# A change to a kernel

A Trainium2 kernel in raw Bass. Each change is traced through the code before it is run; then its result is given, and at the end why.

## The inputs

From the reference program:

~~~python
kernel_name = 'mk_sandwich_d1_jaxref_r8_614a85'
_drawn_inputs = setup_inputs
def setup_inputs(seed: int=0):
    np.random.seed(seed)
    _w = jnp.asarray
    def _L0_attn_setup():
        import jax, jax.numpy as jnp
        import numpy as np
        DIM = 128
        key = jax.random.key(seed)
        kx, kw = jax.random.split(key)
        x = jax.random.normal(kx, (4, 256, DIM), dtype=jnp.float32)
        W_qkv = jax.random.normal(kw, (3 * DIM, DIM), dtype=jnp.float32) * DIM ** (-0.5)
        return {'x': x, 'W_qkv': W_qkv}
    _L0_attn_in = _L0_attn_setup()
    def _L0_ffn_setup():
        import jax, jax.numpy as jnp
        import numpy as np
        D_IN, D_HID = (128, 512)
        def _ternary(key, shape):
            return jax.random.randint(key, shape, -1, 2).astype(jnp.float32)
        def _tlin(x, w, s):
            return jnp.einsum('bsi,oi->bso', x, w) * s
        key = jax.random.key(seed)
        ks = jax.random.split(key, 12)
        inv = lambda fan: 1.0 / np.sqrt(fan).astype(np.float32)
        return {'x': jax.random.normal(ks[0], (4, 256, D_IN), dtype=jnp.float32), 'w1_w': _ternary(ks[1], (D_HID, D_IN)), 'w1_s': jax.random.uniform(ks[2], (D_HID,), dtype=jnp.float32) * inv(D_IN), 'w2_w': _ternary(ks[3], (D_HID, D_IN)), 'w2_s': jax.random.uniform(ks[4], (D_HID,), dtype=jnp.float32) * inv(D_IN), 'h1_w': _ternary(ks[5], (D_HID, D_HID)), 'h1_s': jax.random.uniform(ks[6], (D_HID,), dtype=jnp.float32) * inv(D_HID), 'h2_w': _ternary(ks[7], (D_HID, D_HID)), 'h2_s': jax.random.uniform(ks[8], (D_HID,), dtype=jnp.float32) * inv(D_HID), 'w3_w': _ternary(ks[9], (D_IN, D_HID)), 'w3_s': jax.random.uniform(ks[10], (D_IN,), dtype=jnp.float32) * inv(D_HID)}
    _L0_ffn_in = _L0_ffn_setup()
    _d = {'L0_attn_x': _L0_attn_in['x'], 'L0_attn_W_qkv': _L0_attn_in['W_qkv'], 'L0_ffn_w1_w': _L0_ffn_in['w1_w'], 'L0_ffn_w1_s': _L0_ffn_in['w1_s'], 'L0_ffn_w2_w': _L0_ffn_in['w2_w'], 'L0_ffn_w2_s': _L0_ffn_in['w2_s'], 'L0_ffn_h1_w': _L0_ffn_in['h1_w'], 'L0_ffn_h1_s': _L0_ffn_in['h1_s'], 'L0_ffn_h2_w': _L0_ffn_in['h2_w'], 'L0_ffn_h2_s': _L0_ffn_in['h2_s'], 'L0_ffn_w3_w': _L0_ffn_in['w3_w'], 'L0_ffn_w3_s': _L0_ffn_in['w3_s']}
    _x0 = _d['L0_attn_x']
    _d['L0_attn_x'] = jax.random.normal(jax.random.fold_in(jax.random.key(seed), 1), (8, 256, 128), dtype=_x0.dtype)
    del _x0
    return _d
def setup_inputs(seed=0):
    import zlib
    import numpy as np
    out = dict(_drawn_inputs(seed))
    spreads = {}
    factors = {}
    for name, (base, spread) in spreads.items():
        noise = np.random.default_rng([zlib.crc32(name.encode()), seed]).standard_normal(out[name].shape)
        drawn = base * np.exp(spread * noise) if base else spread * noise
        out[name] = jnp.asarray(drawn.astype(out[name].dtype))
    for name, factor in factors.items():
        out[name] = (out[name] * factor).astype(out[name].dtype)
    return out
~~~

## The kernel

This version passes the check below. Parts that the changes do not touch are left out, as marked.

~~~python
from contextlib import ExitStack
import numpy as np
import concourse.bass as bass
from concourse import mybir
P = 128
BATCHES, SEQ, D = 8, 256, 128
HID = 512
TILES = BATCHES * SEQ // P
KT = HID // P
EPS = 1e-5
SCALE = float(D) ** -0.5
SIZES = (2, 4, 4, 4, 2)
BLOCKS = len(SIZES)
LAST = BLOCKS - 1
TB = max(SIZES)
TOK = TB * P
T0 = [sum(SIZES[:b]) for b in range(BLOCKS + 1)]
G0 = [t // 2 for t in T0]
def width(b):
    return SIZES[b] * P
def tiles(b):
    return slice(T0[b], T0[b + 1])
def batches(b):
    return range(SIZES[b] // 2)
S_W1, S_W2, S_H1, S_H2, S_W3 = 0, KT, 2 * KT, 3 * KT, 4 * KT
N_SCALES = 4 * KT + 1
def sandwich_kernel(nc, x, w_attn, w12, h1, h2, w3, scales, out):
    f32, f32r = mybir.dt.float32, mybir.dt.float32r
    ACT, ALU = mybir.ActivationFunctionType, mybir.AluOpType
    AX = mybir.AxisListType.X
# ... lines 31 to 33 left out
    with ctx:
        def sb(name, shape, dt=f32):
            return ctx.enter_context(nc.sbuf_tensor(name, shape, dt))
        def bank(name):
            return ctx.enter_context(nc.psum_tensor(name, [P, 512], f32))
        def sem(name):
            return ctx.enter_context(nc.semaphore(name))
        LN_X, LN_O, LN_X1, LN_Y = range(4)
        LOW_PARTS = ((0, 3), (3, 6))
        wa_raw = sb("wa_raw", [P, 3 * D])
        rstd = sb("rstd", [P, 4, TILES])
# ... lines 45 to 57 left out
        w3_scaled = sb("w3_scaled", [P, KT * D])
        xs = sb("xs", [P, TILES, D])
        x1 = sb("x1", [P, TILES, D])
        outs = sb("outs", [P, TILES, D])
        xn2 = sb("xn2", [P, TB, D])
        y_n = sb("y_n", [P, TB, D])
        yT = sb("yT", [P, TOK])
        low_bits = sb("low_bits", [P, 2 * HID], mybir.dt.bfloat16)
        F = [bank(f"F{i}") for i in range(4)]
        A = [bank(f"A{i}") for i in range(4)]
        class Lane:
            pass
        def attention_buffers(n):
            b = Lane()
            b.xn, b.probs = sb(f"xn_{n}", [P, TB, D]), sb(f"probs_{n}", [P, TB, SEQ])
            b.xT, b.gT, b.v = sb(f"xT_{n}", [P, TOK]), sb(f"gT_{n}", [P, TOK]), sb(f"v_{n}", [P, TOK])
            b.pT = sb(f"pT_{n}", [P, 2, TOK])
            return b
        half = TOK // 2
        borrowed, odd, even = Lane(), attention_buffers("odd"), attention_buffers("even")
        low_pairs = sb("low_pairs", [P, HID], mybir.dt.bfloat16)
        warm = nc.const_aps.tensor(1.0, [P, 2 * P], mybir.dt.bfloat16)
        qk = sb("qk", [P, D])
        wv = wa_raw[:, 2 * D:3 * D]
        ident = sb("ident", [P, P])
        ones_sq, w3_diag, w3_row = sb("ones_sq", [P, P]), sb("w3_diag", [P, D]), sb("w3_row", [P, D])
        stats = sb("stats", [P, 4, TILES, 9])
        mv = sb("mv", [P, 4, TILES, 2])
        o_shift = sb("o_shift", [P, TILES])
        y_scaled = sb("y_scaled", [P, TILES])
        y_shift = sb("y_shift", [P, TILES])
        sc = sb("sc", [P, N_SCALES])
        minus_half = sb("minus_half", [P, TB])
        ones = sb("ones", [P, 1])
        low_sums = sb("low_sums", [P, 6])
        flags = sb("flags", [1, 2])
        borrowed.xn = act_full[:, 1, 0:half].rearrange("p (t d) -> p t d", d=D)
        borrowed.probs = act_full[:, 2, :].rearrange("p (t m) -> p t m", m=SEQ)
        borrowed.xT, borrowed.gT = act_full[:, 0, 0:half], act_full[:, 0, half:TOK]
        borrowed.v, borrowed.pT = act_full[:, 1, half:TOK], act_full[:, 3:4, :]
        def up_banks(b, o):
            if b < LAST:
                return F[2 * (o % 2)], F[2 * (o % 2) + 1]
            return ((A[0], A[1]), (A[3], A[2]))[o % 2]
        def gated(b):
            return act_full if b < LAST else odd.pT[:, :, :].rearrange("p g (h t) -> p (g h) t", h=2)
        def full_of(n, b):
            return gated(b) if n == 0 else act_full
        class Banks:
            def __init__(self, xT, gT, v, scores, pT, o, x2T):
                self.xT, self.gT, self.v, self.scores, self.pT, self.o, self.x2T = xT, gT, v, scores, pT, o, x2T
        first_banks = Banks(F[0], F[1], F[2], (F[3],), (F[0],), F[1], F[3])
        third_banks = Banks(F[2], F[2], A[2], (A[2], A[2]), (A[3], A[1]), A[0], A[3])
        other_banks = Banks(A[1], A[1], A[2], (A[3], A[0]), (A[3], A[1]), A[0], A[3])
        def lane(b):
            return borrowed if b == 0 else (even, odd)[b % 2]
        def banks(b):
            return {0: first_banks, 2: third_banks}.get(b, other_banks)
        x_loaded = [sem(f"x_loaded{b}") for b in range(BLOCKS)]
        wa_loaded, w12_loaded, sc_loaded = sem("wa_loaded"), sem("w12_loaded"), sem("sc_loaded")
        h1_loaded, h2_loaded, w3_loaded = sem("h1_loaded"), sem("h2_loaded"), sem("w3_loaded")
        w12_rounded, h1_rounded, h2_rounded, w3_rounded = (
            sem("w12_rounded"), sem("h1_rounded"), sem("h2_rounded"), sem("w3_rounded"))
        zeroed, ident_ready, eps_ready = sem("zeroed"), sem("ident_ready"), sem("eps_ready")
        qk_summed, qk_ready = sem("qk_summed"), sem("qk_ready")
        w3_diag_ready, w3_row_in_psum, w3_row_ready, w3_scaled_ready = (
            sem("w3_diag_ready"), sem("w3_row_in_psum"), sem("w3_row_ready"), sem("w3_scaled_ready"))
        low_by_act, low_by_dve, flags_in_psum, flags_ready = (
            sem("low_by_act"), sem("low_by_dve"), sem("flags_in_psum"), sem("flags_ready"))
        chain = sem("vector_chain")
        x1_shifted, y_centred = sem("x1_shifted"), sem("y_centred")
        var_ready = [sem(f"var_ready{i}") for i in range(4)]
        rstd_ready = [sem(f"rstd_ready{i}") for i in range(4)]
        xn_ready, xT_in_psum, gT_in_psum, v_in_psum = sem("xn_ready"), sem("xT_in_psum"), sem("gT_in_psum"), sem("v_in_psum")
        xT_by_act, gT_by_act, v_by_act, pT_by_act = sem("xT_by_act"), sem("gT_by_act"), sem("v_by_act"), sem("pT_by_act")
        xT_by_dve, gT_by_dve, v_by_dve, pT_by_dve = sem("xT_by_dve"), sem("gT_by_dve"), sem("v_by_dve"), sem("pT_by_dve")
        scores_ready, max_ready, probs_ready, sums_ready = sem("scores_ready"), sem("max_ready"), sem("probs_ready"), sem("sums_ready")
        pT_in_psum = sem("pT_in_psum")
        o_in_psum, x1_ready, xn2_ready = sem("o_in_psum"), sem("x1_ready"), sem("xn2_ready")
        x2T_in_psum, x2T_hi_ready, x2T_ready = sem("x2T_in_psum"), sem("x2T_hi_ready"), sem("x2T_ready")
        up_in_psum, silu_ready = sem("up_in_psum"), sem("silu_ready")
        h1_in_psum, h2_in_psum, yT_in_psum = sem("h1_in_psum"), sem("h2_in_psum"), sem("yT_in_psum")
        a_full = [sem(f"a{n}_full") for n in (1, 2, 3)]
        a_hi_ready = [sem(f"a{n}_hi_ready") for n in (1, 2, 3)]
        third_cast = sem("third_layer_cast")
        a_lo_pool = [sem(f"a{n}_lo_pool") for n in (1, 2, 3)]
        a_lo_dve = [sem(f"a{n}_lo_dve") for n in (1, 2, 3)]
        yT_ready, y_in_psum = sem("yT_ready"), sem("y_in_psum")
        y_shift_ready, yn_ready, fourth_yn_ready, out_ready, last_ready, out_stored, last_stored = (
            sem("y_shift_ready"), sem("yn_ready"), sem("fourth_yn_ready"), sem("out_ready"), sem("last_ready"), sem("out_stored"), sem("last_stored"))
        POOL_LO = ((0, 0, 0, 0, 0), (0, 0, 0, 0, 0), (0, 0, 0, 0, 0))
        A1, A2, A3 = range(3)
        def lo_done(n, b, o):
            on_pool = POOL_LO[n]
            if o < on_pool[b]:
                return a_lo_pool[n], sum(on_pool[:b]) + o + 1
            return a_lo_dve[n], KT * b - sum(on_pool[:b]) + o - on_pool[b] + 1
        CAST_SLICES = 1
        def hi_done(n, b, o):
            if n < A3 or b < LAST - 1:
                return a_hi_ready[n], KT * b + o + 1
            if o < CAST_SLICES:
                return third_cast, o + 1
            return a_hi_ready[A3], KT * b + o + 1 - CAST_SLICES
        LOW_ON_DVE = (0, 0, 1, 1, 1, 1)
        def low_half(n):
            if n < 1:
                raw, loaded = w12_raw[:, :], w12_loaded
            elif n < 3:
                raw, loaded = h1_raw[:, 2 * n - 2:2 * n, :].rearrange("p k o -> p (k o)"), h1_loaded
            elif n < 5:
                raw, loaded = h2_raw[:, 2 * n - 6:2 * n - 4, :].rearrange("p k o -> p (k o)"), h2_loaded
            else:
                raw, loaded = w3_raw[:, :], w3_loaded
            return raw.bitcast(mybir.dt.uint16).rearrange("p (n h) -> p n h", h=2)[:, :, 0], loaded
        XT, GT, V, PT = range(4)
        BY_DVE = ((0, 0, 0, 1, 1), (0, 0, 0, 1, 1), (0, 0, 0, 1, 1), (1, 1, 0, 1, 1, 1, 0, 1))
        BY = ((xT_by_act, xT_by_dve), (gT_by_act, gT_by_dve), (v_by_act, v_by_dve), (pT_by_act, pT_by_dve))
        def copied(kind, n):
            e = BY_DVE[kind][n]
            return BY[kind][e], sum(other == e for other in BY_DVE[kind][0:n + 1])
        def wait_copied(engine, kind, n):
            engine.wait_ge(*copied(kind, n))
        def xT_free(engine, b):
            if b > 2:
                engine.wait_ge(scores_ready, G0[b - 1])
                engine.wait_ge(v_in_psum, b - 1)
        def gT_free(engine, b):
            if b > 2:
                engine.wait_ge(scores_ready, G0[b - 1])
        def attended(engine, b):
            if b > 2:
                engine.wait_ge(o_in_psum, G0[b - 1])
        def layer_bank(n, b, o):
            if n == A1 and b == LAST and o < 2:
                return A[o]
            return F[o]
        def last_bank(t):
            return F[t]
        def a_used(n, b):
            return ((h1_in_psum, KT * b), (h2_in_psum, KT * b), (yT_in_psum, b))[n]
        block = ctx.enter_context(nc.Block())
        @block.sync
        def _(sp):
            def load_x(b):
                sp.dma_start(xs[:, tiles(b), :].rearrange("p (g j) d -> p g (j d)", j=2),
                             x_view[:, G0[b]:G0[b + 1], :]).then_inc(x_loaded[b], 16)
            def store(b):
                sp.wait_ge(out_ready, b + 1)
                sp.dma_start(out_view[:, G0[b]:G0[b + 1], :],
                             outs[:, tiles(b), :].rearrange("p (g j) d -> p g (j d)", j=2)).then_inc(out_stored, 16)
            def store_first_of_last():
                sp.wait_ge(last_ready, 1)
                sp.dma_start(out_view[:, G0[LAST], 0:D], outs[:, T0[LAST], :]).then_inc(out_stored, 16)
            load_x(0)
            sp.dma_start(wa_raw[:, :], w_attn).then_inc(wa_loaded, 16)
            load_x(1)
            sp.dma_start(sc[:, :], scales).then_inc(sc_loaded, 16)
            load_x(2)
            sp.dma_start(w12_raw[:, :], w12).then_inc(w12_loaded, 16)
            sp.dma_start(h1_raw[:, :, :], h1.rearrange("(k p) o -> p k o", p=P)).then_inc(h1_loaded, 16)
            sp.dma_start(h2_raw[:, :, :], h2.rearrange("(k p) o -> p k o", p=P)).then_inc(h2_loaded, 16)
            load_x(3)
            sp.dma_start(w3_raw[:, :], w3).then_inc(w3_loaded, 16)
            load_x(4)
            store(0)
            store(1)
            store(2)
            store(3)
            store_first_of_last()
            sp.wait_ge(out_stored, 16 * (LAST + 1))
            sp.wait_ge(last_stored, 16)
        @block.gpsimd
        def _(pool):
            nc.gpsimd.memset(ident[:, :], 0.0).then_inc(zeroed, 1)
            nc.gpsimd.memset(minus_half[:, :], -0.5).then_inc(zeroed, 1)
            nc.gpsimd.memset(ones[:, :], 1.0).then_inc(zeroed, 1)
            nc.gpsimd.memset(ones_sq[:, :], 1.0).then_inc(zeroed, 1)
            nc.gpsimd.memset(stats[:, :, :, 6:8], 0.0).then_inc(eps_ready, 1)
            nc.gpsimd.memset(stats[:, :, :, 8:9], D * EPS).then_inc(eps_ready, 1)
            pool.wait_ge(zeroed, 4)
            nc.gpsimd.affine_select(out=ident[:, :], in_=ident[:, :], compare_op=ALU.not_equal, fill=1.0, base=0,
                                    pattern=[[-1, P]], channel_multiplier=1).then_inc(ident_ready, 1)
            def round_w12():
                nc.gpsimd.dma_start(w12_hi[:, :], w12).then_inc(w12_rounded, 16)
            def round_h1():
                nc.gpsimd.dma_start(h1_hi[:, :, :], h1.rearrange("(k p) o -> p k o", p=P)).then_inc(h1_rounded, 16)
            def round_h2():
                nc.gpsimd.dma_start(h2_hi[:, :, :], h2.rearrange("(k p) o -> p k o", p=P)).then_inc(h2_rounded, 16)
            def round_w3():
                nc.gpsimd.dma_start(w3_hi[:, :], w3).then_inc(w3_rounded, 16)
            def rsqrt(ln, b):
                pool.wait_ge(var_ready[ln], b + 1)
                nc.gpsimd.tensor_tensor(rstd[:, ln, tiles(b)], mv[:, ln, tiles(b), 1], minus_half[:, 0:SIZES[b]],
                                        ALU.pow).then_inc(rstd_ready[ln], 1)
            def rsqrt_last(t):
                n = T0[LAST] + t
                pool.wait_ge(var_ready[LN_Y], LAST + t + 1)
                nc.gpsimd.tensor_tensor(rstd[:, LN_Y, n:n + 1], mv[:, LN_Y, n, 1:2], minus_half[:, 0:1],
                                        ALU.pow).then_inc(rstd_ready[LN_Y], 1)
            def lo_part(n, b, o):
                c = slice(0, width(b))
                pool.wait_ge(*hi_done(n, b, o))
                pool.wait_ge(a_full[n], KT * b + o + 1)
                nc.gpsimd.tensor_tensor(a_lo[n][:, o, c], full_of(n, b)[:, o, c], a_hi[n][:, o, c].bitcast(f32),
                                        ALU.subtract).then_inc(a_lo_pool[n], 1)
            def last_add(b):
                if b == LAST - 1:
                    pool.wait_ge(fourth_yn_ready, SIZES[b])
                else:
                    pool.wait_ge(yn_ready, T0[b + 1])
                pool.wait_ge(x1_ready, b + 1)
                nc.gpsimd.tensor_tensor(outs[:, tiles(b), :], y_n[:, 0:SIZES[b], :], x1[:, tiles(b), :], ALU.add).then_inc(out_ready, 1)
            rsqrt(LN_X, 0)
            rsqrt(LN_X, 1)
            round_w12()
            rsqrt(LN_X, 2)
            round_h1()
            round_h2()
            round_w3()
            rsqrt(LN_O, 0)
            rsqrt(LN_X1, 0)
            rsqrt(LN_O, 1)
            rsqrt(LN_X1, 1)
            rsqrt(LN_X, 3)
            rsqrt(LN_X, 4)
            rsqrt(LN_O, 2)
            rsqrt(LN_Y, 0)
            last_add(0)
            rsqrt(LN_X1, 2)
            rsqrt(LN_O, 3)
            rsqrt(LN_Y, 1)
            rsqrt(LN_X1, 3)
            last_add(1)
            rsqrt(LN_O, 4)
            rsqrt(LN_Y, 2)
            rsqrt(LN_X1, 4)
            last_add(2)
            rsqrt(LN_Y, 3)
            last_add(3)
            rsqrt_last(0)
            rsqrt_last(1)
        @block.scalar
        def _(act):
            def hi_from_psum(dst, src, ready, n, done):
                act.wait_ge(ready, n)
                nc.scalar.activation(dst, src, ACT.Copy).then_inc(done, 1)
            def exps(b, g):
                act.wait_ge(max_ready, G0[b] + g + 1)
                if b > 2:
                    act.wait_ge(pT_in_psum, G0[b - 1])
                for j in range(2):
                    t = T0[b] + 2 * g + j
                    nc.scalar.activation(lane(b).probs[:, 2 * g + j, :], banks(b).scores[g][:, j * SEQ:(j + 1) * SEQ], ACT.Exp,
                                         bias=neg_max[:, t:t + 1], accum_out=sums[:, t:t + 1]).then_inc(probs_ready, 1)
            def xT_copy(b):
                c = slice(0, width(b))
                xT_free(act, b)
                hi_from_psum(lane(b).xT[:, c], banks(b).xT[:, c], xT_in_psum, b + 1, xT_by_act)
            def gT_copy(b):
                c = slice(0, width(b))
                gT_free(act, b)
                hi_from_psum(lane(b).gT[:, c], banks(b).gT[:, c], gT_in_psum, b + 1, gT_by_act)
            def v_copy(b):
                c = slice(0, width(b))
                attended(act, b)
                hi_from_psum(lane(b).v[:, c], banks(b).v[:, c], v_in_psum, b + 1, v_by_act)
            def pT_copy(b, g):
                attended(act, b)
                hi_from_psum(lane(b).pT[:, g, :], banks(b).pT[g][:, :], pT_in_psum, G0[b] + g + 1, pT_by_act)
            def x2T_high(b):
                c = slice(0, width(b))
                if b > 0:
                    act.wait_ge(up_in_psum, KT * b)
                hi_from_psum(x2T_hi[:, c], banks(b).x2T[:, c], x2T_in_psum, b + 1, x2T_hi_ready)
            def silu(b, o):
                c = slice(0, width(b))
                act.wait_ge(up_in_psum, KT * b + o + 1)
                if KT * b + o >= 2:
                    act.wait_ge(a_full[A1], KT * b + o - 1)
                if b == 0 and o == 0:
                    act.wait_ge(sc_loaded, 16)
                nc.scalar.activation(silu1[:, o % 2, c], up_banks(b, o)[0][:, c], ACT.Silu,
                                     scale=sc[:, S_W1 + o:S_W1 + o + 1]).then_inc(silu_ready, 1)
            def gelu(n, b, o):
                c = slice(0, width(b))
                s = (S_H1, S_H2)[n - 1] + o
                act.wait_ge((h1_in_psum, h2_in_psum)[n - 1], KT * b + o + 1)
                if n == A2 and b == LAST:
                    act.wait_ge(*lo_done(A3, b - 1, o))
                else:
                    act.wait_ge(*lo_done(n - 1, b, o))
                nc.scalar.activation(act_full[:, o, c], layer_bank(n - 1, b, o)[:, c], ACT.Gelu, scale=sc[:, s:s + 1]).then_inc(a_full[n], 1)
            def gelu_high(n, b, o):
                c = slice(0, width(b))
                s = (S_H1, S_H2)[n - 1] + o
                act.wait_ge((h1_in_psum, h2_in_psum)[n - 1], KT * b + o + 1)
                if b > 0:
                    act.wait_ge(*a_used(n, b))
                nc.scalar.activation(a_hi[n][:, o, c], layer_bank(n - 1, b, o)[:, c], ACT.Gelu, scale=sc[:, s:s + 1]).then_inc(a_hi_ready[n], 1)
            def scaled_yT(b):
                c = slice(0, width(b))
                act.wait_ge(yT_in_psum, b + 1)
                if b > 0:
                    act.wait_ge(y_in_psum, b)
                nc.scalar.activation(yT[:, c], A[2][:, c], ACT.Copy, scale=sc[:, S_W3:S_W3 + 1]).then_inc(yT_ready, 1)
            def y_normalised(b):
                act.wait_ge(y_shift_ready, b + 1)
                if b > 0:
                    act.wait_ge(out_ready, b)
                for t in range(SIZES[b]):
                    n = T0[b] + t
                    nc.scalar.activation(y_n[:, t, :], A[2][:, t * D:(t + 1) * D], ACT.Identity,
                                         bias=y_shift[:, n:n + 1], scale=rstd[:, LN_Y, n:n + 1]).then_inc(yn_ready, 1)
            def low_sum(n):
                half_words, loaded = low_half(n)
                act.wait_ge(loaded, 16)
                before = sum(not dve_has for dve_has in LOW_ON_DVE[0:n])
                if before > 0:
                    act.wait_ge(low_by_act, before)
                columns = KT * D if n == 5 else 2 * HID
                nc.scalar.activation(low_bits[:, 0:columns], half_words, ACT.Copy,
                                     accum_out=low_sums[:, n:n + 1]).then_inc(low_by_act, 1)
            def qk_copy():
                act.wait_ge(qk_summed, 1)
                nc.scalar.activation(qk[:, :], F[3][:, 0:D], ACT.Copy, scale=SCALE).then_inc(qk_ready, 1)
            def w3_diagonal():
                act.wait_ge(sc_loaded, 16)
                act.wait_ge(ident_ready, 1)
                nc.scalar.activation(w3_diag[:, :], ident[:, :], ACT.Copy, scale=sc[:, S_W3:S_W3 + 1]).then_inc(w3_diag_ready, 1)
            def w3_row_copy():
                act.wait_ge(w3_row_in_psum, 1)
                nc.scalar.activation(w3_row[:, :], A[3][:, 0:D], ACT.Copy).then_inc(w3_row_ready, 1)
            def store_second_of_last():
                act.wait_ge(last_ready, 2)
                act.dma_start(out_view[:, G0[LAST], D:2 * D], outs[:, T0[LAST] + 1, :]).then_inc(last_stored, 16)
            qk_copy()
            xT_copy(0)
# ... lines 396 to 526 left out
        def _(dve):
            links = [0]
            def link(ins):
                links[0] += 1
                ins.then_inc(chain, 1)
                dve.wait_ge(chain, links[0])
            def lo_from(dst, full, hi, hi_sem, n, done):
                dve.wait_ge(hi_sem, n)
                nc.vector.tensor_tensor(dst, full, hi.bitcast(f32), ALU.subtract).then_inc(done, 1)
            def statistics(b, ln, tile):
                written = []
                def aggregate(t):
                    dve.wait_ge(chain, written[t])
                    return nc.vector.bn_aggr(mv[:, ln, T0[b] + t, :], stats[:, ln, T0[b] + t, :])
                for t in range(SIZES[b]):
                    nc.vector.bn_stats(stats[:, ln, T0[b] + t, 0:6], tile(t)).then_inc(chain, 1)
                    links[0] += 1
                    written.append(links[0])
# ... lines 545 to 549 left out
            def normalise(b, ln, src, dst, done):
                dve.wait_ge(rstd_ready[ln], b + 1)
                for t in range(SIZES[b]):
                    n = T0[b] + t
                    nc.vector.tensor_scalar(dst[:, t, :], src[:, n, :], mv[:, ln, n, 0:1], rstd[:, ln, n:n + 1],
                                            ALU.subtract, ALU.mult).then_inc(done, 1)
            def x_statistics(b):
                dve.wait_ge(x_loaded[b], 16)
                if b == 0:
                    dve.wait_ge(eps_ready, 2)
                statistics(b, LN_X, lambda t: xs[:, T0[b] + t, :])
            def x_normalised(b):
                if b > 2:
                    dve.wait_ge(xT_in_psum, b - 1)
                normalise(b, LN_X, xs, lane(b).xn, xn_ready)
            def copy_from_psum(dst, src, ready, n, done):
                dve.wait_ge(ready, n)
                nc.vector.tensor_copy(dst, src).then_inc(done, 1)
            def xT_copy(b):
                c = slice(0, width(b))
                xT_free(dve, b)
                copy_from_psum(lane(b).xT[:, c], banks(b).xT[:, c], xT_in_psum, b + 1, xT_by_dve)
            def gT_copy(b):
                c = slice(0, width(b))
                gT_free(dve, b)
                copy_from_psum(lane(b).gT[:, c], banks(b).gT[:, c], gT_in_psum, b + 1, gT_by_dve)
            def v_copy(b):
                c = slice(0, width(b))
                attended(dve, b)
                copy_from_psum(lane(b).v[:, c], banks(b).v[:, c], v_in_psum, b + 1, v_by_dve)
            def pT_copy(b, g):
                attended(dve, b)
                copy_from_psum(lane(b).pT[:, g, :], banks(b).pT[g][:, :], pT_in_psum, G0[b] + g + 1, pT_by_dve)
            def maxima(b, g):
                t = T0[b] + 2 * g
                dve.wait_ge(scores_ready, G0[b] + g + 1)
                nc.vector.tensor_reduce(neg_max[:, t:t + 2], banks(b).scores[g][:, :].rearrange("p (j m) -> p j m", j=2),
                                        AX, ALU.max, negate=True).then_inc(max_ready, 1)
            def squared_sums(b):
                dve.wait_ge(probs_ready, T0[b + 1])
                s = sums[:, tiles(b)]
                nc.vector.scalar_tensor_tensor(stats[:, LN_O, tiles(b), 8], s, D * EPS, s, ALU.mult, ALU.mult).then_inc(sums_ready, 1)
            def attention_out(b):
                dve.wait_ge(o_in_psum, G0[b + 1])
                dve.wait_ge(sums_ready, b + 1)
                statistics(b, LN_O, lambda t: banks(b).o[:, t * D:(t + 1) * D])
            def x1_block(b):
                dve.wait_ge(rstd_ready[LN_O], b + 1)
                for t in range(SIZES[b]):
                    n = T0[b] + t
                    last = nc.vector.scalar_tensor_tensor(x1[:, n, :], banks(b).o[:, t * D:(t + 1) * D], rstd[:, LN_O, n:n + 1],
                                                          xs[:, n, :], ALU.mult, ALU.add)
                last.then_inc(x1_ready, 1)
                nc.vector.tensor_tensor(o_shift[:, tiles(b)], mv[:, LN_O, tiles(b), 0], rstd[:, LN_O, tiles(b)], ALU.mult)
                dve.wait_ge(x1_ready, b + 1)
                statistics(b, LN_X1, lambda t: x1[:, T0[b] + t, :])
            def x1_normalised(b):
                if b > 0:
                    dve.wait_ge(x2T_in_psum, b)
                normalise(b, LN_X1, x1, xn2, xn2_ready)
            def x2T_low(b):
                c = slice(0, width(b))
                lo_from(x2T_lo[:, c], banks(b).x2T[:, c], x2T_hi[:, c], x2T_hi_ready, b + 1, x2T_ready)
            def gate(b, o):
                c = slice(0, width(b))
                dve.wait_ge(silu_ready, KT * b + o + 1)
                if b == LAST:
                    attended(dve, LAST + 1)
                elif b > 0:
                    dve.wait_ge(*lo_done(A3, b - 1, o))
                nc.vector.scalar_tensor_tensor(gated(b)[:, o, c], up_banks(b, o)[1][:, c], sc[:, S_W2 + o:S_W2 + o + 1],
                                               silu1[:, o % 2, c], ALU.mult, ALU.mult).then_inc(a_full[A1], 1)
            def high(n, b, o):
                c = slice(0, width(b))
                if b > 0 and o == 0:
                    dve.wait_ge(*a_used(n, b))
                dve.wait_ge(a_full[n], KT * b + o + 1)
                nc.vector.tensor_copy(a_hi[n][:, o, c], full_of(n, b)[:, o, c]).then_inc(hi_done(n, b, o)[0], 1)
            def low(n, b, o):
                c = slice(0, width(b))
                dve.wait_ge(a_full[n], KT * b + o + 1)
                lo_from(a_lo[n][:, o, c], full_of(n, b)[:, o, c], a_hi[n][:, o, c], *hi_done(n, b, o), a_lo_dve[n])
            def y_statistics(b):
                dve.wait_ge(y_in_psum, b + 1)
                statistics(b, LN_Y, lambda t: A[2][:, t * D:(t + 1) * D])
            def y_shifts(b):
                dve.wait_ge(rstd_ready[LN_Y], b + 1)
                link(nc.vector.tensor_tensor(y_scaled[:, tiles(b)], mv[:, LN_Y, tiles(b), 0], rstd[:, LN_Y, tiles(b)], ALU.mult))
                nc.vector.scalar_tensor_tensor(y_shift[:, tiles(b)], y_scaled[:, tiles(b)], -1.0, o_shift[:, tiles(b)],
                                               ALU.mult, ALU.subtract).then_inc(y_shift_ready, 1)
            def shift_x1(b):
                for t in range(T0[b], T0[b + 1]):
                    nc.vector.tensor_scalar(x1[:, t, :], x1[:, t, :], o_shift[:, t:t + 1], None, ALU.subtract).then_inc(x1_shifted, 1)
            def w3_scale():
                dve.wait_ge(w3_loaded, 16)
                dve.wait_ge(w3_row_ready, 1)
                nc.vector.tensor_tensor(w3_scaled[:, :].rearrange("p (k d) -> p k d", d=D), w3_raw[:, :].rearrange("p (k d) -> p k d", d=D),
                                        w3_row[:, :].unsqueeze(1).to_broadcast([P, KT, D]), ALU.mult).then_inc(w3_scaled_ready, 1)
            def y_normalised(b):
                dve.wait_ge(y_shift_ready, b + 1)
                dve.wait_ge(out_ready, b)
                for t in range(SIZES[b]):
                    n = T0[b] + t
                    nc.vector.tensor_scalar(y_n[:, t, :], A[2][:, t * D:(t + 1) * D], rstd[:, LN_Y, n:n + 1], y_shift[:, n:n + 1],
                                            ALU.mult, ALU.add).then_inc(fourth_yn_ready, 1)
            def last_statistics(t):
                n = T0[LAST] + t
                dve.wait_ge(y_in_psum, LAST + t + 1)
                link(nc.vector.bn_stats(stats[:, LN_Y, n, 0:6], last_bank(t)[:, 0:D]))
                nc.vector.bn_aggr(mv[:, LN_Y, n, :], stats[:, LN_Y, n, :]).then_inc(var_ready[LN_Y], 1)
            def last_centred(t):
                n = T0[LAST] + t
                dve.wait_ge(var_ready[LN_Y], LAST + t + 1)
                nc.vector.tensor_scalar(outs[:, n, :], last_bank(t)[:, 0:D], mv[:, LN_Y, n, 0:1], None, ALU.subtract).then_inc(y_centred, 1)
            def last_out(t):
                n = T0[LAST] + t
                dve.wait_ge(rstd_ready[LN_Y], LAST + t + 1)
                dve.wait_ge(y_centred, t + 1)
                dve.wait_ge(x1_shifted, t + 1)
                nc.vector.scalar_tensor_tensor(outs[:, n, :], outs[:, n, :], rstd[:, LN_Y, n:n + 1], x1[:, n, :],
                                               ALU.mult, ALU.add).then_inc(last_ready, 1)
            def low_sum(n):
                half_words, loaded = low_half(n)
                dve.wait_ge(loaded, 16)
                before = sum(LOW_ON_DVE[0:n])
                if before > 0:
                    dve.wait_ge(low_by_dve, before)
                pairs = (KT * D if n == 5 else 2 * HID) // 2
                nc.vector.scalar_tensor_tensor(low_pairs[:, 0:pairs], half_words[:, 0:pairs], 0.0, half_words[:, pairs:2 * pairs],
                                               ALU.add, ALU.max, accum_out=low_sums[:, n:n + 1]).then_inc(low_by_dve, 1)
            def copy_flags(group):
                dve.wait_ge(flags_in_psum, group + 1)
                first, end = LOW_PARTS[group]
                nc.vector.tensor_reduce(flags[0:1, group:group + 1], (F[1], A[1])[group][0:1, 0:end - first], AX, ALU.max).then_inc(flags_ready, 1)
            x_statistics(0)
            x_normalised(0)
            x_statistics(1)
            x_statistics(2)
            x_normalised(1)
            maxima(0, 0)
            x_normalised(2)
            pT_copy(0, 0)
            squared_sums(0)
            low_sum(2)
            attention_out(0)
            maxima(1, 0)
            x1_block(0)
            maxima(1, 1)
            copy_flags(0)
            x1_normalised(0)
            low_sum(3)
            x2T_low(0)
            pT_copy(1, 0)
            low_sum(4)
            squared_sums(1)
            gate(0, 0)
            gate(0, 1)
            high(A1, 0, 0)
            high(A1, 0, 1)
            low(A1, 0, 0)
            low(A1, 0, 1)
            low_sum(5)
            gate(0, 2)
            high(A1, 0, 2)
            maxima(2, 0)
            low(A1, 0, 2)
            attention_out(1)
            gate(0, 3)
            high(A1, 0, 3)
            copy_flags(1)
            low(A1, 0, 3)
            x1_block(1)
            low(A2, 0, 0)
            low(A2, 0, 1)
            low(A2, 0, 2)
            low(A2, 0, 3)
            x1_normalised(1)
            x_statistics(3)
            low(A3, 0, 0)
            x2T_low(1)
            x_normalised(3)
            maxima(2, 1)
            pT_copy(2, 0)
            low(A3, 0, 1)
            gate(1, 0)
            gate(1, 1)
            low(A3, 0, 2)
            low(A3, 0, 3)
            high(A1, 1, 0)
            high(A1, 1, 1)
            low(A1, 1, 0)
            pT_copy(2, 1)
            squared_sums(2)
            low(A1, 1, 1)
            gate(1, 2)
            high(A1, 1, 2)
# ... lines 746 to 846 left out
            y_statistics(3)
            low(A2, 4, 2)
            low(A2, 4, 3)
            w3_scale()
            y_shifts(3)
            y_normalised(3)
            last_statistics(0)
            last_statistics(1)
            last_centred(0)
            last_centred(1)
            last_out(0)
            last_out(1)
        @block.tensor
        def _(pe):
            flag = {}
            def sum_flags(group):
                if group == 0:
                    pe.wait_ge(x1_ready, 1)
                else:
                    wait_copied(pe, PT, G0[2] - 1)
                parts = range(*LOW_PARTS[group])
                on_dve = sum(LOW_ON_DVE[0:parts[-1] + 1])
                if on_dve > 0:
                    pe.wait_ge(low_by_dve, on_dve)
                if on_dve < parts[-1] + 1:
                    pe.wait_ge(low_by_act, parts[-1] + 1 - on_dve)
                nc.tensor.matmul((F[1], A[1])[group][0:1, 0:len(parts)], ones[:, :], low_sums[:, parts[0]:parts[-1] + 1],
                                 start=True, stop=True).then_inc(flags_in_psum, 1)
            def read_flag(group):
                pe.wait_ge(flags_ready, group + 1)
                flag[group] = pe.value_load(flags[0:1, group:group + 1].bitcast(mybir.dt.int32))
            def x_transposes(b):
                if b == 2:
                    wait_copied(pe, V, 0)
                elif b > 2:
                    if SIZES[b - 1] == 4:
                        wait_copied(pe, PT, G0[b] - 1)
                    if b == 3:
                        pe.wait_ge(flags_ready, 2)
                    else:
                        wait_copied(pe, GT, b - 1)
                for t in range(SIZES[b]):
                    pe.wait_ge(xn_ready, T0[b] + t + 1)
                    last = nc.tensor.transpose(banks(b).xT[:, t * P:(t + 1) * P], lane(b).xn[:, t, :], ident[:, :])
                last.then_inc(xT_in_psum, 1)
            def g_projection(b):
                c = slice(0, width(b))
                wait_copied(pe, XT, b)
                if b == 0:
                    pe.wait_ge(qk_ready, 1)
                nc.tensor.matmul(banks(b).gT[:, c], qk[:, :], lane(b).xT[:, c], start=True, stop=True).then_inc(gT_in_psum, 1)
            def v_projection(b):
                wait_copied(pe, XT, b)
                if b == 0:
                    pe.wait_ge(wa_loaded, 16)
                if b > 1:
                    wait_copied(pe, V, b - 1)
                if b > 2:
                    pe.wait_ge(yn_ready, T0[b - 2])
                for t in range(SIZES[b]):
                    c = slice(t * P, (t + 1) * P)
                    last = nc.tensor.matmul(banks(b).v[:, c], lane(b).xT[:, c], wv, start=True, stop=True)
                last.then_inc(v_in_psum, 1)
            def scores(b, g):
                wait_copied(pe, GT, b)
                if b == 1 and g == 0:
                    pe.wait_ge(w3_row_ready, 1)
                elif b == 2:
                    if g == 0:
                        wait_copied(pe, V, 2)
                    else:
                        pe.wait_ge(probs_ready, T0[2] + 2)
                elif b > 2:
                    pe.wait_ge((x2T_ready, x1_ready)[g], b)
                keys = slice(g * SEQ, (g + 1) * SEQ)
                for j in range(2):
                    c = slice((2 * g + j) * P, (2 * g + j + 1) * P)
                    last = nc.tensor.matmul(banks(b).scores[g][:, j * SEQ:(j + 1) * SEQ], lane(b).gT[:, c], lane(b).xT[:, keys],
                                            start=True, stop=True)
                last.then_inc(scores_ready, 1)
            def probs_transposes(b, g):
                bank = banks(b).pT[g]
                pe.wait_ge(probs_ready, T0[b] + 2 * g + 2)
                if b == 0:
                    wait_copied(pe, XT, 0)
                elif b == 2:
                    pe.wait_ge(*((x2T_ready, b), (flags_ready, 2))[g])
                elif g == 1:
                    wait_copied(pe, GT, b)
                for h in range(2):
                    for j in range(2):
                        c = (2 * h + j) * P
                        last = nc.tensor.transpose(bank[:, c:c + P], lane(b).probs[:, 2 * g + j, h * P:(h + 1) * P], ident[:, :])
                last.then_inc(pT_in_psum, 1)
            def attend(b, g):
                wait_copied(pe, PT, G0[b] + g)
                wait_copied(pe, V, b)
                if b == 0:
                    wait_copied(pe, GT, 0)
                elif g == 0:
                    if SIZES[b] == 4 and b != 2:
                        pe.wait_ge(probs_ready, T0[b + 1])
                    elif b > 1:
                        pe.wait_ge(x1_ready, b)
                for j in range(2):
                    c = slice((2 * g + j) * D, (2 * g + j + 1) * D)
                    for h in range(2):
                        last = nc.tensor.matmul(banks(b).o[:, c], lane(b).pT[:, g, (2 * h + j) * P:(2 * h + j + 1) * P],
                                                lane(b).v[:, (2 * g + h) * D:(2 * g + h + 1) * D], start=(h == 0), stop=(h == 1))
                last.then_inc(o_in_psum, 1)
            def x2_transposes(b):
                for t in range(SIZES[b]):
                    pe.wait_ge(xn2_ready, T0[b] + t + 1)
                    last = nc.tensor.transpose(banks(b).x2T[:, t * P:(t + 1) * P], xn2[:, t, :], ident[:, :])
                last.then_inc(x2T_in_psum, 1)
            def slow_branch(n, groups, lo_again):
                with pe.If(flag[n] != 0):
                    for out, terms in groups:
                        for k, (_, w_raw, x_hi, _) in enumerate(terms):
                            nc.tensor.matmul(out, w_raw, x_hi.bitcast(f32), start=(k == 0), stop=False, skip_group_check=True)
                        for k, (w_hi, _, _, x_lo) in enumerate(terms[:lo_again]):
                            nc.tensor.matmul(out, w_hi, x_lo, start=False, stop=False, skip_group_check=True)
            def up_groups(b, o):
                w = slice(0, width(b))
                groups = []
                for m in range(2):
                    c = slice(m * HID + o * P, m * HID + (o + 1) * P)
                    groups.append((up_banks(b, o)[m][:, w], [(w12_hi[:, c], w12_raw[:, c], x2T_hi[:, w], x2T_lo[:, w])]))
                return groups
            def up_high(b, o):
                pe.wait_ge(x2T_hi_ready, b + 1)
                if b == 0:
                    pe.wait_ge(w12_rounded, 16)
                    if o == 1:
                        pe.wait_ge(x2T_ready, 1)
                        wait_copied(pe, GT, 2)
                if o >= 2:
# ... lines 984 to 990 left out
            def up_low(b, o):
                groups = up_groups(b, o)
                slow_branch(0, groups, 0)
                pe.wait_ge(x2T_ready, b + 1)
                for bank, ((w_hi, _, _, x_lo),) in groups:
                    last = nc.tensor.matmul(bank, w_hi, x_lo, start=False, stop=True)
                last.then_inc(up_in_psum, 1)
# ... lines 998 to 1030 left out
            def high_terms(n, b, groups, ks):
                for k in ks:
                    pe.wait_ge(*hi_done(n, b, k))
                    if b == 0 and k == 0:
                        pe.wait_ge((h1_rounded, h2_rounded, w3_rounded)[n], 16)
                    for out, terms in groups:
                        nc.tensor.matmul(out, terms[k][0], terms[k][2], start=(k == 0), stop=False)
            def low_terms(n, b, groups, ks):
                last = []
                for k in ks:
                    pe.wait_ge(*lo_done(n, b, k))
                    last = [nc.tensor.matmul(out, terms[k][0], terms[k][3], start=False, stop=(k == KT - 1)) for out, terms in groups]
                return last
            def begin(n, b, slices, early):
                groups = groups_of(n, b, slices)
                bank_free(n, b, slices)
                high_terms(n, b, groups, range(early))
                low_terms(n, b, groups, range(early))
            def end(n, b, slices, early):
                groups = groups_of(n, b, slices)
                if early == 0:
                    bank_free(n, b, slices)
                high_terms(n, b, groups, range(early, KT))
                slow_branch((0, 1, 1)[n], groups, early)
                for last in low_terms(n, b, groups, range(early, KT)):
                    last.then_inc((h1_in_psum, h2_in_psum, yT_in_psum)[n], 1)
            def last_down(t, k):
                pe.wait_ge(a_full[A3], KT * LAST + k + 1)
                if k == 0:
                    pe.wait_ge(w3_scaled_ready, 1)
                    pe.wait_ge(a_full[A3], KT * LAST + t + 1)
                last = nc.tensor.matmul(last_bank(t)[:, 0:D], act_full[:, k, t * P:(t + 1) * P], w3_scaled[:, k * D:(k + 1) * D],
                                        start=(k == 0), stop=(k == KT - 1))
                if k == KT - 1:
                    last.then_inc(y_in_psum, 1)
            def w3_broadcast():
                pe.wait_ge(w3_diag_ready, 1)
                nc.tensor.matmul(A[3][:, 0:D], ones_sq[:, :], w3_diag[:, :], start=True, stop=True).then_inc(w3_row_in_psum, 1)
            def y_transposes(b):
                pe.wait_ge(yT_ready, b + 1)
                for t in range(SIZES[b]):
                    last = nc.tensor.transpose(A[2][:, t * P:(t + 1) * P], yT[:, t * P:(t + 1) * P], ident[:, :])
                last.then_inc(y_in_psum, 1)
            def keep_warm(bank, n):
                for _ in range(n):
                    nc.tensor.matmul(bank[:, 0:256], warm[:, 0:P], warm[:, :], start=True, stop=True)
            def qk_product():
                pe.wait_ge(wa_loaded, 16)
                nc.tensor.matmul(F[3][:, 0:D], wa_raw[:, 0:D], wa_raw[:, D:2 * D], start=True, stop=True).then_inc(qk_summed, 1)
            keep_warm(A[0], 13)
            qk_product()
# ... lines 1082 to 1084 left out
            keep_warm(A[0], 2)
            g_projection(0)
            v_projection(0)
            scores(0, 0)
            w3_broadcast()
            keep_warm(F[0], 8)
            x_transposes(1)
            x_transposes(2)
            probs_transposes(0, 0)
            g_projection(1)
            attend(0, 0)
            scores(1, 0)
            v_projection(1)
            scores(1, 1)
            g_projection(2)
            sum_flags(0)
            v_projection(2)
            read_flag(0)
            x2_transposes(0)
            probs_transposes(1, 0)
            probs_transposes(1, 1)
            up_high(0, 0)
            up_low(0, 0)
            up_high(0, 1)
            up_low(0, 1)
            attend(1, 0)
            up_high(0, 2)
            up_low(0, 2)
            up_high(0, 3)
            up_low(0, 3)
            scores(2, 0)
            attend(1, 1)
            begin(A1, 0, (0, 1), 3)
            sum_flags(1)
            scores(2, 1)
            read_flag(1)
            end(A1, 0, (0, 1), 3)
            end(A1, 0, (2,), 0)
            end(A1, 0, (3,), 0)
            begin(A2, 0, (0, 1), 3)
            end(A2, 0, (0, 1), 3)
            end(A2, 0, (2,), 0)
            x2_transposes(1)
            end(A2, 0, (3,), 0)
            up_high(1, 0)
            probs_transposes(2, 0)
            up_low(1, 0)
            up_high(1, 1)
            up_low(1, 1)
# ... lines 1134 to 1234 left out
def kernel(**inputs):
# ... lines 1236 to 1250 left out
    args = [nc.dram_tensor(name, v.shape, mybir.dt.from_np(v.dtype), kind="ExternalInput").ap() for name, v in arrays.items()]
    out = nc.dram_tensor("out", (BATCHES, SEQ, D), mybir.dt.float32, kind="ExternalOutput").ap()
# ... lines 1253 to 1256 left out
~~~

## The check

Each version is built for the chip and then run in the instruction-level simulator with its race detector on. The run must end, and the outputs must be finite and agree with the reference within bounds. A version can fail by a data race, a semaphore race, a deadlock, NaN or inf, wrong values, a read of memory that it has not written, or a refusal by the build. The simulator fills memory that was never written with NaN and refuses most reads of bytes that still belong to an earlier tile. The race detector takes semaphore waits and drains, with what follows from them, as order. Queue order serves between TensorE's matmuls and transposes, except in the row-tile case below; on another engine it does not order a compute instruction's write after an earlier compute instruction's read, whatever the distance. It also counts as data races, when nothing orders them, two engines on one PSUM bank and 32-partition quadrant, reads included; two matmuls from different row tiles of one tiling mode into one bank and quadrant; and two Pool instructions in which different Q7 cores both read or both write the same 16 partitions, the cores being counted from each operand's start partition. A wait on an engine's compute instruction covers its earlier compute instructions. Most reads of SBUF or PSUM bytes last written under another tensor's name are refused, padding included.

## Change 1, to the kernel above

~~~diff
--- before.py
+++ after.py
@@ -261,6 +261,14 @@
                 pool.wait_ge(a_full[n], KT * b + o + 1)
                 nc.gpsimd.tensor_tensor(a_lo[n][:, o, c], full_of(n, b)[:, o, c], a_hi[n][:, o, c].bitcast(f32),
                                         ALU.subtract).then_inc(a_lo_pool[n], 1)
+            def x_normalised(b):
+                if b > 2:
+                    pool.wait_ge(xT_in_psum, b - 1)
+                pool.wait_ge(rstd_ready[LN_X], b + 1)
+                for t in range(SIZES[b]):
+                    n = T0[b] + t
+                    nc.gpsimd.tensor_scalar(lane(b).xn[:, t, :], xs[:, n, :], mv[:, LN_X, n, 0:1], rstd[:, LN_X, n:n + 1],
+                                            ALU.subtract, ALU.mult).then_inc(xn_ready, 1)
             def last_add(b):
                 if b == LAST - 1:
                     pool.wait_ge(fourth_yn_ready, SIZES[b])
@@ -272,6 +280,7 @@
             rsqrt(LN_X, 1)
             round_w12()
             rsqrt(LN_X, 2)
+            x_normalised(2)
             round_h1()
             round_h2()
             round_w3()
@@ -280,6 +289,7 @@
             rsqrt(LN_O, 1)
             rsqrt(LN_X1, 1)
             rsqrt(LN_X, 3)
+            x_normalised(3)
             rsqrt(LN_X, 4)
             rsqrt(LN_O, 2)
             rsqrt(LN_Y, 0)
@@ -687,7 +697,6 @@
             x_statistics(2)
             x_normalised(1)
             maxima(0, 0)
-            x_normalised(2)
             pT_copy(0, 0)
             squared_sums(0)
             low_sum(2)
@@ -727,7 +736,6 @@
             x_statistics(3)
             low(A3, 0, 0)
             x2T_low(1)
-            x_normalised(3)
             maxima(2, 1)
             pT_copy(2, 0)
             low(A3, 0, 1)
~~~

### Trace

1. Hunks, in order.
 - Hunk 1 adds a Pool `x_normalised(b)`. It touches `xn_ready`, `rstd_ready[LN_X]`, `xT_in_psum`, `lane(b).xn`, `xs`, `mv` and `rstd`.
 - Hunk 2 calls it for b=2 after `rsqrt(LN_X, 2)` on Pool.
 - Hunk 3 calls it for b=3 after `rsqrt(LN_X, 3)` on Pool.
 - Hunk 4 removes the DVE `x_normalised(2)`, between `maxima(0, 0)` and `pT_copy(0, 0)`.
 - Hunk 5 removes the DVE `x_normalised(3)`, between `x2T_low(1)` and `maxima(2, 1)`.

2. Constants. `SIZES = (2, 4, 4, 4, 2)` gives T0 = [0, 2, 6, 10, 14, 16]. `lane(2)` is `even`, `lane(3)` is `odd`, `lane(1)` is `odd`, and `lane(0)` is `borrowed`.

3. Are the new operands legal on Pool? `xs`, `xn`, `mv` and `rstd` are all SBUF fp32, and no PSUM operand appears. The two pointer scalars, `mv[:, LN_X, n, 0:1]` and `rstd[:, LN_X, n:n + 1]`, share fp32. Every operand starts at partition 0 with 128 partitions, so each Q7 core works on the 16 partitions it owns. Nothing is refused here.

4. Are the inputs written before the read? For b=2, `pool.wait_ge(rstd_ready[LN_X], 3)` waits on Pool's own third `rsqrt`. That one waited `var_ready[LN_X]` at 3, which comes from the DVE statistics that produced `mv`. Part of `statistics` is left out, but `rsqrt` already depends on that count. DVE itself waited `x_loaded[2]` at 16 before reading `xs`, so the load is ordered through it. The read-after-write of `rstd` on Pool has the explicit wait, so it is closed.

5. Is the destination free? `even.xn` at b=2 has no earlier user, because b=0 uses `borrowed` and b=1 uses `odd`. At b=3, `odd.xn` was read by the block 1 transposes. `pool.wait_ge(xT_in_psum, 2)` waits for the second transpose group, which is block 1. Both are closed.

6. Can Pool stall in a cycle? At b=3 Pool waits `xT_in_psum` at 2. PE reaches `x_transposes(1)` after block 0 work, which needs Pool only for `rsqrt(LN_X, 0)`, `rsqrt(LN_X, 1)` and setup, all earlier in the Pool stream. At b=2 nothing beyond its own `rsqrt` is awaited. No cycle appears in the printed lines.

7. Who increments `xn_ready` now? DVE adds 2 for block 0 and 4 for block 1 in the printed calls. Pool adds 4 for block 2 and 4 for block 3. Block 4 still has its DVE call in lines left out, if it is unchanged. The PE wait is `pe.wait_ge(xn_ready, T0[b] + t + 1)`: block 1 waits 3, 4, 5, 6 and block 2 waits 7 to 10. These totals name a particular block only if the blocks increment in order.

8. Is Pool's block 2 ordered after DVE's block 1? The DVE order is `x_statistics(1)`, `x_statistics(2)`, `x_normalised(1)`. Pool's block 2 needs `var_ready[LN_X]` at 3, which `x_statistics(2)` gives before `x_normalised(1)` starts. The guard `if b > 2` skips the `xT_in_psum` wait at b=2. The only other Pool work between is `round_w12()` and `rsqrt(LN_X, 2)`, and neither waits on `xn_ready`. So nothing orders the two sets of increments.

9. By hand: after block 0 `xn_ready` is 2. Pool's first tile of block 2 may raise it to 3 while DVE has not finished `xn[:, 0, :]` of block 1. PE then passes `wait_ge(xn_ready, 3)` in `x_transposes(1)` and reads `odd.xn` with no order after its DVE write. Even where DVE happens to come first, value 3 can be met by either engine's increment. That is a semaphore race, with an unordered SBUF read behind it.

10. Is block 0 exposed too? Its DVE normalise precedes `x_statistics(2)` on DVE, and the wait on the later DVE instruction covers earlier ones. So counts 1 and 2 are ordered before Pool's increments.

11. Are later blocks exposed? Pool's block 3 waits `xT_in_psum` at 2, hence comes after the block 1 transposes and their waits. Block 4 on DVE waits `rstd_ready[LN_X]` at 5, from a Pool instruction after block 3. These are ordered; only blocks 1 and 2 clash.

12. Weighing: the mixed increments on `xn_ready` at values 3 to 6 exist on every schedule, since the code has no order between them. The data race on `odd.xn` is a consequence of the same wait. The forecast is that the semaphore race is reported first, with a data race as the nearer alternative.

Verdict before the run: it fails with a semaphore race (chance of passing: 4 in 100).

### Result

The version failed with a semaphore race.

~~~text
SemaphoreRace: Pool (I-95) increments semaphore 139:xn_ready from 6 to 7 and is not ordered after PE (I-1265)'s wait for it >= 3, which can be met by DVE (I-578) (incremented it to 3) and also by this update: on hardware the wait may pass after either.
~~~

## Trying a fix

Steps 8 and 9 found this: PE's wait for 3 on `xn_ready` is block 1's first; DVE I-578 raised it to 3. Pool I-95 took it from 6 to 7, for block 2, with no order after that wait or the increments it counted.

~~~diff
--- before.py
+++ after.py
@@ -266,4 +266,5 @@
                     pool.wait_ge(xT_in_psum, b - 1)
                 pool.wait_ge(rstd_ready[LN_X], b + 1)
+                pool.wait_ge(xn_ready, T0[b])
                 for t in range(SIZES[b]):
                     n = T0[b] + t
~~~

Pool's block 2 now waits for 6, so its increments follow all that block 1's waits count. At block 3 the wait for 10 is met by Pool's own block 2. DVE reaches `x_normalised(1)` needing only Pool's first two `rsqrt` calls, so no cycle forms there. Block 4 is likely still on DVE, after Pool's fifth `rsqrt(LN_X, 4)`. The remaining risk is an edge that left-out lines drew from the removed DVE calls; it looks small. Chance of passing: 88 in 100.

The patched version passed the check.

The run confirms that the added Pool wait removes the reported race and that the build does not deadlock; the patched version was not run on a chip. It cures the fault and keeps the move, giving up overlap of Pool's block 2 with DVE's `x_normalised(1)`. A separate semaphore for Pool's increments, with PE's waits and counts rewritten to match, should also serve; that was not run. "needing only Pool's first two `rsqrt` calls" is false: `x_statistics(0)` also waits `eps_ready`, from Pool memsets. Block 4's place was a guess at left-out lines.

## Why change 1 failed

For a wait for at least a count, an increment that it did not count is safe when it is ordered after the wait, or after the increments that the wait counted. The message states the failing case: the wait may pass after either update.

In the kernel before the change the waits in `x_transposes` were sound because all the printed `xn_ready` increments came from one DVE stream, in block order.

A chip would be exposed too (not run): the Trainium skill's architecture page says engines synchronize only through semaphores, so PE could transpose `odd.xn` before DVE wrote it.

The trace in hindsight. The forecast was right. Steps 8 and 9 decided it, and both hold. Step 12 is narrow: beyond "values 3 to 6", block 2's waits for 7 to 9 are mixed as well, since 2 + 4 Pool increments plus one from DVE also make 7. Step 11's reason for Pool's block 3 covers only block 1's waits; block 2's are ordered before Pool's block 3 because `x_statistics(3)` follows `attention_out(1)` on DVE, and PE issues `attend(1, 0)` after `x_transposes(2)`. The result settles the choice between semaphore race and data race as first report. The patched version still reads `odd.xn`, but not unordered as step 9 names it. Steps 4 and 7 lean partly on left-out lines: `statistics` and block 4's DVE call.

To carry over. When part of a loop's work moves to another engine but keeps incrementing one counting semaphore, check that every increment a wait is not meant to count is ordered after that wait, or after the increments it counts. A gate on an input that is ready before the old engine's earlier block does not by itself order the moved work behind that block.
